# A change to a kernel

A Trainium2 kernel in raw Bass. Each change is traced through the code before it is run; then its result is given, and at the end why.

## The inputs

The reference program's inputs, by name, type and shape:

~~~text
x: float32 [4, 750, 128]
L0_tok_Wl: float32 [124, 128]
L0_tok_bl: float32 [124]
L0_tok_bias: float32 [128]
L0_tok_Wc: float32 [512, 128, 31]
L0_tok_bc: float32 [512]
L0_tok_W2: float32 [128, 512]
L0_tok_b2: float32 [128]
L0_attn_W_qkv: float32 [128, 192]
L0_attn_W_out: float32 [64, 128]
L0_attn_b_out: float32 [128]
L0_ffn_Wa: float32 [3, 160, 160]
L0_ffn_ba: float32 [3, 160]
L0_ffn_Ws: float32 [3, 160, 160]
L0_ffn_bs: float32 [3, 160]
L1_attn_k: float32 [8, 128, 60, 60]
L1_attn_v: float32 [8, 128, 60, 60]
L1_attn_w_qkvs: float32 [128, 128]
L1_attn_fc_w: float32 [128, 128]
L1_attn_fc_b: float32 [128]
L1_attn_gamma: float32 [128]
L1_attn_beta: float32 [128]
L1_ffn_router_w: float32 [64, 128]
L1_ffn_bias: float32 [64]
L1_ffn_shared_w_gate: float32 [2, 64, 128]
L1_ffn_shared_w_up: float32 [2, 64, 128]
L1_ffn_shared_w_down: float32 [2, 128, 64]
L1_ffn_w_gate: float32 [64, 64, 128]
L1_ffn_w_up: float32 [64, 64, 128]
L1_ffn_w_down: float32 [64, 128, 64]
~~~

## The kernel

This version passes the check below. Parts that the changes do not touch are left out, as marked.

~~~python
from contextlib import ExitStack, contextmanager
import numpy as np
import concourse.bass as bass
from concourse import mybir
F32 = mybir.dt.float32
F16 = mybir.dt.float16
ALU = mybir.AluOpType
ACT = mybir.ActivationFunctionType
AX = mybir.AxisListType.X
B, T_IN, C = 4, 750, 128
HEADS, TAPS = 4, 31
HID = 512
MC = HID // 128
T = T_IN - TAPS + 1
P = 120
# ... lines 16 to 18 left out
WT = 96
WIN = WT + TAPS - 1
ROW = HEADS * WIN
NW = 8
GW = 4
TP = NW * WT
KEYS = 7200
KW = 128
KT = KEYS // KW
TAIL = KEYS - KT * KW
CH = 4 * KW
NCH = KEYS // CH
TILES = KT + 1
CHUNKS = NCH + 1
MAXIMA = NCH * R + 1
E, FF, TOPK = 64, 64, 6
CAP = int(B * T * TOPK * 2.0 / E)
PAIRS = E // 2
NSEQ = PAIRS + 1
MT = 480
NMC = B * T // MT
ALLP = (PAIRS + 1) * NMC
SETS = 3
ASETS = 4
GSETS = 4
GATED = [[n for n in range(1, NSEQ) if n % GSETS == u] for u in range(GSETS)]
EPS = 1e-5
SELU_SCALE = 1.0507009873554804934193349852946
SELU_ALPHA = 1.6732632423543772848170429916717
W_SCALE = 256.0
X_SCALE = 16.0
A_SCALE = 4.0
NWP = 6
EV, OD = (TAPS + 1) // 2, TAPS // 2
XP = TP // 2
WPIECE = 2 * (EV // 2) * 128
DOWN, ATTN, MIX, MAX = "down", "attn", "mix", "max"
MIX_SPAN, ATTN_SPAN = (1, 43), (3, 48)
ATTN_STEPS = ([("stats", 0), ("norm", 0), ("transpose", 0), ("query", 0), ("value", 0), ("score", 0), ("turn", 0)]
              + [x for r in range(R - 1) for x in (("score", r + 1), ("weigh", r), ("turn", r + 1))]
              + [("weigh", R - 1), ("stats", 1), ("norm", 1), ("stats", 2), ("norm", 2), ("transpose", 1),
                 ("query", 1)])
MIX_STEPS = ([("logits", 0), ("logits", 1), ("taps", 0), ("taps", 1)]
             + [x for j in range(NW) for x in (("band", j), ("apply", j))] + [("split", 0)])
MIX_ALONE = ([("logits", 0), ("logits", 1), ("taps", 0), ("taps", 1), ("high", 0), ("low", 0), ("band", 0)]
             + [x for j in range(NW - 1) for x in (("band", j + 1), ("apply", j))]
# ... lines 65 to 71 stand in the diff
    first = [at for at in range(QUARTERS) if at % 12 in (1, 2, 3, 5, 6, 9, 10)]
    if b == B - 2:
        return list(zip(first, range(len(first))))
    if b != B - 1:
        return []
    times = sorted(list(range(QUARTERS - 2)) + [at for at in range(QUARTERS - 2) if at % 12 in (2, 6, 10)])
    return list(zip(times, range(len(first), R * NCH + 1)))
def max_slot(n):
    last = dict((k, at) for at, k in max_steps(B - 1))
    return 3 if last.get(n, 0) >= 6 and (n % 2 or n == R * NCH) else 2
def slot_before(n):
    return max([k for k in range(n) if max_slot(k) == max_slot(n)], default=None)
def side_steps(b):
    down = [(DOWN, b - 1, "h", k) for k in range(2)] if b else []
    attn = [(ATTN, b - 1, *x) for x in ATTN_STEPS] if b else []
    mix = [(MIX, b + 1, *x) for x in MIX_STEPS] if b + 1 < B else []
    steps = [(at, (MIX, 0, *x)) for at, x in WEIGHTS_AT.items()] if b == 0 else []
    if b == B - 1:
        steps.append((QUARTERS - 2, (MAX, 0, "shift", 0)))
    for row, (first, last) in ((mix, MIX_SPAN), (down + attn, ATTN_SPAN)):
        times = [LONG.get(x[2:], 1) for x in row]
        steps += [(first + sum(times[:n]) * (last - first) // sum(times), x) for n, x in enumerate(row)]
    return sorted(steps, key=lambda x: x[0])
def layer_order(b):
    steps = side_steps(b)
    for i in range(QUARTERS):
        yield i // 12, i // 4 % 3, i % 4, [n for at, n in max_steps(b) if at == i], [x for at, x in steps if at == i]
def shared_turns():
    turns, left, read = {}, {}, {"act_read": 0, "dve_read": 0}
    steps = [(MIX, 0, *x) for x in MIX_ALONE]
    for b in range(B + 1):
        for x in steps + [(DOWN, B - 1, "h", k) for k in range(2)] * (b == B):
            kind, at, what, k = x
            if what not in ("logits", "band", "apply", "h"):
                continue
            bank = 5 if kind == DOWN and at == B - 1 else 3
            if kind == MIX and at == 0:
                bank = ((1, 2) if what == "band" else (3, 0))[k % 2]
            reader = "act_read" if what == "band" else "dve_read"
# ... lines 111 to 116 left out
PAIR_S = {x: n + 1 for n, x in enumerate([("transpose", 0), ("value", 0)] + [("score", r) for r in range(R)]
                                         + [("transpose", 1)])}
PAIR_T = {x: n + 1 for n, x in enumerate([("query", 0)] + [x for r in range(R) for x in (("turn", r), ("weigh", r))]
# ... lines 120 to 123 left out
POST_STEPS = [("pe", "turn", 0, 1, 0), ("act", "turn", 0, 2, 3), ("pe", "turn", 1, 2, 3), ("act", "turn", 1, 3, 6),
              ("pe", "fc", 0, 3, 6), ("dve", "fc", 0, 4, 9), ("pe", "fc", 1, 4, 9), ("dve", "fc", 1, 5, 12),
              ("dve", "sum", 0, 6, 14), ("dve", "sum", 1, 7, 16), ("dve", "stats", 0, 8, 18), ("dve", "stats", 1, 9, 20),
              ("dve", "stats", 2, 10, 22), ("act", "norm", 0, 12, 25), ("act", "norm", 1, 13, 27),
              ("dve", "gamma", 0, 14, 29), ("dve", "gamma", 1, 15, 31), ("dve", "beta", 0, 16, 34),
              ("dve", "beta", 1, 17, 36), ("dve", "add", 0, 18, 38), ("dve", "add", 1, 19, 40),
              ("dve", "stats", 3, 20, 42), ("dve", "stats", 4, 21, 44), ("dve", "stats", 5, 22, 46),
              ("act", "norm", 2, 24, 49), ("act", "norm", 3, 25, 51), ("pe", "x", 0, 26, 53), ("act", "x", 0, 27, 56),
# ... lines 132 to 139 left out
END_STEPS = [("dve", "sum", 0, 0, 45), ("dve", "sum", 1, 0, 46), ("dve", "stats", 0, 0, 47), ("dve", "stats", 1, 0, 48),
             ("dve", "stats", 2, 0, 49), ("act", "norm", 0, 0, 51), ("act", "norm", 1, 0, 52), ("dve", "add", 0, 0, 53),
             ("dve", "add", 1, 0, 54), ("dve", "stats", 3, 0, 55), ("dve", "stats", 4, 0, 56),
             ("dve", "stats", 5, 1, 0), ("act", "norm", 2, 1, 4), ("act", "norm", 3, 1, 5), ("pe", "x", 0, 1, 7),
# ... lines 144 to 146 left out
SOLO_STEPS = ([("dve", "stats", 0, 1), ("dve", "stats", 1, 2), ("dve", "stats", 2, 2), ("act", "norm", 0, 4),
               ("act", "norm", 1, 5)]
              + [x for n, what in enumerate(("x", "query", "value")) for k in range(2)
# ... lines 150 to 174 left out
USE = {x: n + 1 for n, x in enumerate(beside(None, "pe"))}
# ... lines 176 to 179 left out
DONE = {x: n + 1 for n, x in enumerate(ITEMS)}
TURN = {x: n for n, x in enumerate(x for x in ITEMS if x[1] != "tail")}
# ... lines 182 to 191 left out
        before = self.base + self.n - first * per
# ... lines 193 to 213 left out
def tower(nc, d, out):
    ctx = ExitStack()
    with ctx:
        def sb(name, shape, dt=F32):
            return ctx.enter_context(nc.sbuf_tensor(name, shape, dt))
# ... lines 219 to 224 left out
        ident = sb("ident", [128, 128])
        ones = sb("ones", [128, 128])
        ones16 = sb("ones16", [128, 128], F16)
        causal = sb("causal", [P, P])
        before = sb("before", [P, P], F16)
        bc_sb = sb("bc_sb", [128, MC])
        tokb = sb("tokb", [128, 1])
        w2_sb = sb("w2_sb", [128, MC, C])
        rows = sb("rows", [P, 6, C])
        rw_sb = sb("rw_sb", [128, E])
        rb_sb = sb("rb_sb", [P, E])
# ... lines 236 to 241 left out
        stats = sb("stats", [P, R, 6])
# ... lines 243 to 284 left out
        taps = [gates32[0:WT, n * ROW:n * ROW + GW * HEADS * TAPS].rearrange("p (a k) -> p a k", k=TAPS) for n in range(2)]
        band = [gates32[0:WT, n * ROW:(n + 1) * ROW] for n in range(2)]
        xsum = gates32[:, 2 * ROW:2 * ROW + XP]
        region_c = Region(sb("region_c", [128, REGION_C]), REGION_C)
        wq_sb = region_c.take(128)[0:64]
        wk_sb = region_c.take(128)[0:64]
        wv_sb = region_c.take(128)[0:64]
        wo_sb = region_c.take(128)[0:64]
        w1_sb = region_c.take(128)
        fc_sb = region_c.take(128)
        region_c.at = 0
        xn = region_c.take(R, C)[0:P]
        yT = region_c.take(T)
        qg = region_c.take(T)
        v0 = region_c.take(R, C)[0:P]
        pr = region_c.take(T)[0:P]
        prT = region_c.take(T)[0:P]
        at_c = region_c.at
        region_c.at = 0
        wc_f = [region_c.take(WPIECE) for _ in range(2)]
        region_c.at = 0
        p_hi = [region_c.take(T, dtype=F16) for _ in range(2)]
        p_lo = [region_c.take(T, dtype=F16) for _ in range(2)]
        region_c.at = at_c
        even_sb = region_c.take(HALF + 1)
        z_even = region_c.take(HALF)
        z_odd = region_c.take(HALF)
        zn = region_c.take(HALF)
        bandT = [gates32[0:WIN, 2 * ROW:2 * ROW + HEADS * WT]]
        wq_sb = region_c.take(128)[0:64]
        wk_sb = region_c.take(128)[0:64]
        wv_sb = region_c.take(128)[0:64]
        wo_sb = region_c.take(128)[0:64]
        w1_sb = region_c.take(128)
        fc_sb = region_c.take(128)
        keys_at = region_c.at - 6 * 128
        ytmp = region_c.take(TP)
        xt = ytmp
        mask = region_c.take(2, TAPS)[0:WT]
        wmx = region_c.take(GW * HEADS)[0:WT]
        wsum = region_c.take(GW * HEADS)[0:WT]
        wrs = region_c.take(GW * HEADS)[0:WT]
# ... lines 327 to 332 stand in the diff
        xw += [region_k.take(C)[0:WIN] for _ in range(NBAND - 2)]
        assert region_k.at <= region_k.words
        region_c.at = keys_at
        kf = [region_c.take(CH) for _ in range(2)]
        region_c.at = keys_at + CH
        k16 = region_c.take(CH, dtype=F16)
        region_c.at = keys_at + 2 * CH
        vf = [region_c.take(CH) for _ in range(2)]
        kf_tail = region_c.take(TAIL)
        vf_tail = region_c.take(TAIL)
        region_c.at += -region_c.at % 8
        vt = [region_c.take(2, CH, dtype=F16) for _ in range(2)]
        vt_tail = region_c.take(2, KW, dtype=F16)
        k16 = [k16, vt[1][:, 0]]
        region_c.at = keys_at
        wf = [region_c.take(NSEQ * 128 // NWP) for _ in range(2)]
        region_c.at = 2 * T
        xnT = region_c.take(T)
        probs = region_c.take(R, E + 2)[0:P]
        rep = region_c.take(R, E + 2)[0:P]
        slot = rep
        top8 = region_c.take(R, 8)[0:P]
        top6 = region_c.take(R, 8)[0:P]
        msk = region_c.take(R, E, dtype=F16)[0:P]
        y0 = region_c.take(R, C)[0:P]
        gate2 = y0[:, :, 0:E]
        gate_t = region_c.take(T)[0:E]
        router_end = region_c.at
        shift = [region_c.take(R, P, dtype=F16)[0:P] for _ in range(2)]
        mxk = region_c.take(R, CHUNKS)[0:P]
        assert region_c.at <= keys_at
        region_c.at = 3 * T
        xn_l = region_c.take(R, C)[0:P]
        v0_l = region_c.take(R, C)[0:P]
        pr_l = region_c.take(T)[0:P]
        assert region_c.at <= router_end
        prT_l = xn_l.rearrange("p r c -> p (r c)")[:, 0:T]
        yT_l, qg_l = (gates32[:, n * T:(n + 1) * T] for n in range(2))
        region_c.at = 0
        region_k.at = KSET
        out_cm = region_k.take(MT)
        sg = [region_k.take(MT) for _ in range(SETS)]
        ac = [region_k.take(MT) for _ in range(ASETS)]
        a_hi = [region_k.take(MT, dtype=F16) for _ in range(ASETS)]
        a_lo = [region_k.take(MT, dtype=F16) for _ in range(ASETS)]
        fin = region_k.take(MT // P, C)[0:P]
        region_c.at = 0
# ... lines 380 to 386 stand in the diff
            s_full s_free t_full t_free nmax_ready norm_done var_ready rstd_ready q_hi_done q_done
            post_full post_free k16_in k16_ready first_ps first_free klo_ready v_split mx_ps mx_free shift_ready
            st_ps p_hi_ready exp_sum lo_ready pv_done acc_free rden_ready wf_done
            shifted_logits logits_exp msk_ready gates_ready gate_turned gates_out
            gate_ps up_ps up_free silu_done a_ready a_hi_ready a_lo_ready down_done
            out_cm_ready out_ps fin_ready fin_out""".split()
        s = {n: sem(n) for n in names}
        s_written = [sem(f"band_written{u}") for u in range(2)]
        s_wc = [sem(f"wc_in{u}") for u in range(2)]
        s_band = [sem(f"band_in{u}") for u in range(NBAND)]
        s_kf = [sem(f"kf_in{u}") for u in range(2)]
        s_vf = [sem(f"vf_in{u}") for u in range(2)]
        s_wf = [sem(f"wf_in{u}") for u in range(2)]
        s_tail = sem("tail_in")
        s_gt = [sem(f"gates_in{u}") for u in range(GSETS)]
        s_vt = [sem(f"v_turned{u}") for u in range(2)]
        s_vt_tail = sem("v_tail_turned")
        def bank(n, parts=128):
            return ps[0:parts, n]
        def two(n, parts=128):
            return ps[0:parts, n:n + 2, 0:HALF]
        def halves(ap):
            return ap.rearrange("p (a b) -> p a b", a=2)
        def band_taps(i):
            return bass.AP(tensor=band_dram.tensor, offset=i * ROW,
                           ap=[[NW * ROW + 1, WT], [WIN, GW * HEADS], [1, TAPS]])
        def taps_of(n):
            piece = wc_f[n % 2].rearrange("p (t c) -> p t c", c=128)
            return piece[:, 0:8], piece[:, 8:16]
        def product_bank(b, m, p):
            return (MC * b + m + p) % 2
        def attn_banks(b):
            return 4
        def band_buffer(b, j):
            if b == 0:
                return (j + 2) % NBAND, j // NBAND + 1
            return j % 2, 1 + NW // 2 * (b - 1) + j // 2 + 1
        def post_bank(b):
# ... lines 425 to 434 stand in the diff
        MIX_IN = 16 * (len(mix_loads) + 2)
        CONST_IN = 16 * (len(const_loads) + len(row_loads) + 1)
        block = ctx.enter_context(nc.Block())
        @block.sync
        def _(sp):
            sp.dma_start(xt, d["xT"][0]).then_inc(s["x_in"], 16)
            sp.dma_start(wl_sb[:], d["WlT"]).then_inc(s["mix_in"], 16)
            sp.dma_start(bl_sb, d["bl"].partition_broadcast(WT)).then_inc(s["mix_in"], 16)
            for dst, name in mix_loads:
                sp.dma_start(dst[:], d[name]).then_inc(s["mix_in"], 16)
# ... lines 445 to 454 stand in the diff
                            sp.wait_ge(s_written[k], 16 * (b + 1))
                    depth = 2 if b else NBAND
                    if j >= depth:
# ... lines 458 to 471 stand in the diff
                sp.wait_ge(s["v_split"], DONE[b, c])
                sp.dma_start_transpose(v_hi[b % 2][:, 4 * c:4 * c + 4, 0:C], vt[u][:, 0]).then_inc(s_vt[u], 16)
                sp.dma_start_transpose(v_lo[b % 2][:, 4 * c:4 * c + 4, :], vt[u][:, 1]).then_inc(s_vt[u], 16)
            def turn_tail(b):
                sp.wait_ge(s["v_split"], DONE[b, "tail"])
                sp.dma_start_transpose(v_hi[b % 2][:, KT:KT + 1, 0:C], vt_tail[:, 0]).then_inc(s_vt_tail, 16)
                sp.dma_start_transpose(v_lo[b % 2][:, KT:KT + 1, :], vt_tail[:, 1]).then_inc(s_vt_tail, 16)
            turns = list(TURN)
            def turn_of(n):
                b, c = turns[n]
                if n == 0:
                    sp.wait_ge(s["prod_full"], 3 * MC * B - 1)
                if (b, c) == (1, 0):
                    sp.wait_ge(s["shared_full"], len(SHARED))
                turn(b, c)
                if c == 0:
                    turn_tail(b)
            for b, c in ITEMS:
                if c == "tail":
                    if b:
                        sp.wait_ge(s["klo_ready"], 2 + DONE[b - 1, "tail"])
                        sp.wait_ge(s["v_split"], DONE[b - 1, "tail"])
                    sp.dma_start(kf_tail, d["k"][b, :, KT * KW:]).then_inc(s_tail, 16)
                    sp.dma_start(vf_tail, d["v"][b, :, KT * KW:]).then_inc(s_tail, 16)
                    continue
                n = TURN[b, c]
                u, at = n % 2, slice(c * CH, (c + 1) * CH)
                if n >= 2:
                    sp.wait_ge(s["klo_ready"], 2 + DONE[turns[n - 2]])
                elif n == 0:
                    sp.wait_ge(s["k16_ready"], NCH)
                else:
                    sp.wait_ge(s["first_ps"], R * NCH + 1)
                sp.dma_start(kf[u], d["k"][b, :, at]).then_inc(s_kf[u], 16)
                if n >= 2:
                    sp.wait_ge(s["v_split"], DONE[turns[n - 2]])
                sp.dma_start(vf[u], d["v"][b, :, at]).then_inc(s_vf[u], 16)
                if n >= 2:
# ... lines 510 to 519 left out
            def spread(c, n):
                u = n % GSETS
                if c or n > GSETS:
                    sp.wait_ge(s["gated_ready"], PAIRS * c + n - GSETS if n > GSETS
# ... lines 524 to 542 left out
        def _(pool):
# ... lines 544 to 548 left out
            g.memset(xsum, 0.0).then_inc(s["zero_ready"], 1)
# ... lines 550 to 555 left out
            g.memset(ones[:], 1.0).then_inc(s["ones_ready"], 1)
            pool.wait_ge(s["mix_in"], MIX_IN)
            pool.dma_start(wc_f[0], d["WcT"][0]).then_inc(s_wc[0], 16)
            own = Order(pool, s["pool_own"])
# ... lines 560 to 594 left out
            pool.wait_ge(s["wprod_ps"], 1)
# ... lines 596 to 598 left out
            for b in range(1, B):
                work = [(at + 0.25, "power", 3 * (b - 1) + x[3] + 1) for at, x in side_steps(b) if x[2] == "stats"]
# ... lines 601 to 624 left out
            def split(b, c):
# ... lines 626 to 629 left out
                pool.wait_ge(s["ones_ready"], 1)
# ... lines 631 to 642 left out
            for b, c in ITEMS:
# ... lines 644 to 663 left out
                if b >= 2:
                    tiles = [t for e, what, k, t, _ in POST_STEPS if (e, what) == ("dve", "stats") and k % 3 == 2]
                    for n, t in enumerate(tiles):
# ... lines 667 to 681 left out
            for n in range(ALLP):
                low_part(n, n % SETS)
                for k in range(2):
                    if (POST, B - 1, "stats", 3 * k + 2) in beside(B, "dve", pair=n):
                        power_of_variance(3 * B + 2 * (B - 1) + k + 1)
        @block.scalar
        def _(act):
            a = nc.scalar
            act.wait_ge(s["ones_ready"], 1)
            a.activation(warm[:], ones[:, 0:1], ACT.Exp).then_inc(s["warm_done"], 1)
            act.wait_ge(s["zero_ready"], 1)
            for n in range(2):
                act.dma_start(band_dram.rearrange("p i (a n) -> p i a n", a=2)[:, :, n],
                              xsum[0:WT, 0:ROW // 2].unsqueeze(1).broadcast_to((WT, NW, ROW // 2))
                              ).then_inc(s["zero_out"], 16)
            def mix(b, what, k):
                if what == "logits":
                    act.wait_ge(s["shifted"], 2 * b + k + 1)
                    a.activation(taps[k], taps[k], ACT.Exp).then_inc(s["exp_done"], 1)
                elif what == "taps":
                    act.wait_ge(s["zero_out"], 32)
                    act.wait_ge(s["w_ready"], 2 * b + k + 1)
                    act.dma_start(band_taps(GW * k), taps[k]).then_inc(s_written[k], 16)
                elif what == "band":
                    turn, bk = shared(b, what, k)
                    act.wait_ge(s["shared_full"], turn)
                    a.activation(bandT[k % 2 * (b == 0)], bank(bk, WIN)[:, 0:HEADS * WT], ACT.Copy
                                 ).then_inc(s["act_read"], 1)
                elif what == "split":
                    act.wait_ge(s["y_mixed"], b + 1)
                    y = ytmp.rearrange("p (n two) -> p n two", two=2)
                    for n, src in enumerate((y[:, :, 0], y[:, :, 1], xsum)):
# ... lines 714 to 728 left out
            def normalise(dst, src, n, rs=range(R)):
                act.wait_ge(s["rstd_ready"], n)
                for r in rs:
                    last = a.activation(dst[:, r, :], src[:, r, :], ACT.Identity, bias=nbias[:, r:r + 1],
# ... lines 733 to 735 left out
            def attn(b, what, k):
                bk = attn_banks(b)
                if what == "norm":
# ... lines 739 to 770 left out
            def weight_products():
                act.wait_ge(s["wprod_ps"], 1)
                for n, (dst, scale) in enumerate(((g0, 64 ** -0.5), (m0, 1.0), (g1, C ** -0.5), (m1, 1.0))):
                    last = a.activation(dst[:], bank(6)[:, 128 * n:128 * (n + 1)], ACT.Copy, scale=scale)
                last.then_inc(s["wprod_sb"], 1)
            for b in range(B):
                for m, p, quarter, early, steps in layer_order(b):
                    if (b, m, p, quarter) == (0, 1, 0, 0):
                        weight_products()
                    if quarter == 3:
# ... lines 781 to 797 left out
            def solo(b, what, k):
                half = slice(k * HALF, (k + 1) * HALF)
                n1 = min(k + 1, 4) * P if k < 4 else HALF
                if what == "norm":
# ... lines 802 to 832 left out
            def end(b, what, k):
                half = slice(k * HALF, (k + 1) * HALF)
                if what == "norm":
# ... lines 836 to 843 left out
            def post(b, what, k):
                bk = post_bank(b)
                half = slice(k * HALF, (k + 1) * HALF)
                if what == "norm":
# ... lines 848 to 914 left out
        def _(dve):
            v = nc.vector
            own = Order(dve, s["dve_own"])
            dve.wait_ge(s["mix_in"], MIX_IN)
            def mix(b, what, k):
                if what == "logits":
                    turn, bk = shared(b, what, k)
                    dve.wait_ge(s["shared_full"], turn)
                    n = GW * HEADS * TAPS
                    own.link(v.tensor_tensor(taps[k].rearrange("p (j h) k -> p j (h k)", j=GW),
# ... lines 925 to 927 left out
                    edge = taps[k][:, 0:HEADS] if k == 0 else taps[k][:, (GW - 1) * HEADS:]
                    own.link(v.tensor_tensor(edge, edge, mask[:, k:k + 1, :].broadcast_to((WT, HEADS, TAPS)),
                                             ALU.add))
                    own.link(v.tensor_reduce(wmx, taps[k], AX, ALU.max))
                    v.tensor_tensor(taps[k], taps[k], wmx.unsqueeze(2).broadcast_to((WT, GW * HEADS, TAPS)),
                                    ALU.subtract).then_inc(s["shifted"], 1)
                    dve.wait_ge(s["shifted"], 2 * b + k + 1)
                elif what == "taps":
                    dve.wait_ge(s["exp_done"], 2 * b + k + 1)
                    own.link(v.tensor_reduce(wsum, taps[k], AX, ALU.add))
                    own.link(v.reciprocal(wrs, wsum))
                    v.tensor_tensor(taps[k], taps[k], wrs.unsqueeze(2).broadcast_to((WT, GW * HEADS, TAPS)),
                                    ALU.mult).then_inc(s["w_ready"], 1)
                elif what == "apply":
                    turn, bk = shared(b, what, k)
                    dve.wait_ge(s["shared_full"], turn)
                    own.link(v.tensor_scalar(ytmp[:, k * WT:(k + 1) * WT], bank(bk)[:, 0:WT], tokb[:], None, ALU.add))
                    dve.sem_inc(s["dve_read"], 1)
                elif what == "split":
# ... lines 947 to 952 left out
                    for n, src in enumerate((y[:, :, 0], y[:, :, 1], xsum)):
# ... lines 954 to 956 left out
                elif what == "low":
                    dve.wait_ge(s["wc_hi_ready"], k + 1)
                    e, o = taps_of(k)
                    for p, src in enumerate((e, o[:, 0:8 - k % 2])):
# ... lines 961 to 975 left out
            def selu(b, m, odd, z):
                n = 2 * (MC * b + m) + odd
                bias = bc_sb[:, m:m + 1]
# ... lines 979 to 1004 left out
            def down(b, k):
                turn, bk = shared(b, "h", k, DOWN)
                dve.wait_ge(s["shared_full"], turn)
                own.link(v.tensor_tensor(h[:, b * R + 3 * k:b * R + 3 * k + 3, :],
                                         bank(bk, P)[:, 0:3 * C].rearrange("p (r c) -> p r c", c=C),
                                         rows[:, 0:1, :].broadcast_to((P, 3, C)), ALU.add))
                dve.sem_inc(s["dve_read"], 1)
            def statistics(src, n, parts=range(3)):
                for part in parts:
                    if part < 2:
                        for r in range(3 * part, 3 * part + 3):
                            last = v.bn_stats(stats[:, r, :], src[:, r, :])
# ... lines 1017 to 1022 left out
                    for r in range(R):
                        last = v.bn_aggr(mv[:, r, :], stats[:, r, :])
                    last.then_inc(s["var_ready"], 1)
                    dve.wait_ge(s["var_ready"], n)
            def attn(b, what, k):
                bk = attn_banks(b)
                x = h[:, b * R:(b + 1) * R, :]
                if (what, k) == ("stats", 0):
# ... lines 1031 to 1036 left out
                elif what == "score":
                    dve.wait_ge(s["s_full"], NS * b + PAIR_S[what, k])
                    diag = bank(bk + k // 3, P)[:, (k % 3) * P:(k % 3 + 1) * P]
                    own.link(v.tensor_tensor(diag, diag, causal[:], ALU.add))
# ... lines 1041 to 1043 left out
                    own.link(last)
                    own.link(v.tensor_reduce(nm[:, k:k + 1], mx2[:, 0:1 + k // 3], AX, ALU.max, negate=True))
                    dve.sem_inc(s["nmax_ready"], 1)
                elif what == "weigh":
                    own.link(v.tensor_reduce(den[:, k:k + 1], sums[:, k, 0:1 + k // 3], AX, ALU.add))
                    own.link(v.reciprocal(rden[:, k:k + 1], den[:, k:k + 1]))
                    dve.wait_ge(s["t_full"], NT * b + PAIR_T[what, k])
                    own.link(v.scalar_tensor_tensor(out=x[:, k, :], in0=bank(bk + 2, P)[:, 0:C],
                                                    scalar=rden[:, k:k + 1], in1=x[:, k, :],
                                                    op0=ALU.mult, op1=ALU.add))
                    dve.sem_inc(s["t_free"], 1)
                elif (what, k) == ("stats", 1):
                    own.link(v.tensor_tensor(x, x, rows[:, 1:2, :].broadcast_to((P, R, C)), ALU.add))
                    statistics(x, 3 * b + 2)
                elif (what, k) == ("stats", 2):
                    dve.wait_ge(s["norm_done"], 3 * b + 2)
                    own.link(v.tensor_tensor(x, x, xn, ALU.add))
                    statistics(x, 3 * b + 3)
                elif (what, k) == ("query", 1):
                    dve.wait_ge(s["q_hi_done"], b + 1)
                    own.link(v.tensor_tensor(halves(q_lo[:, b, :]), two(bk + 2), halves(q_hi[:, b, :]), ALU.subtract))
                    dve.sem_inc(s["t_free"], 1)
                    dve.sem_inc(s["q_done"], 1)
            def shifts(b):
                if b:
                    dve.wait_ge(s["mx_free"], 1 + MAXIMA * b)
                own.link(v.tensor_reduce(nm[:], mxk if b else mx0[:], AX, ALU.max, negate=True))
                v.tensor_tensor(shift[b % 2] if b else shift0[:], ident[0:P, 0:P].unsqueeze(1).broadcast_to((P, R, P)),
                                nm[:].unsqueeze(2).broadcast_to((P, R, P)), ALU.mult).then_inc(s["shift_ready"], 1)
            def first_maximum(n):
                dve.wait_ge(s["first_ps"], n + 1)
                if n == R * NCH:
                    v.tensor_reduce(mx0[:, :, 0], bank(3, P)[:, 0:R * TAIL].rearrange("p (r k) -> p r k", r=R), AX, ALU.max
                                    ).then_inc(s["first_free"], 1)
                    dve.wait_ge(s["first_free"], n + 1)
                    return
                dst = mx0[:, n % R, n // R + 1:n // R + 2]
                v.tensor_reduce(dst, bank(max_slot(n), P), AX, ALU.max).then_inc(s["first_free"], 1)
# ... lines 1082 to 1090 stand in the diff
                        product_done(b, m, p)
                    for n in early[1:]:
                        first_maximum(n)
                    for kind, at, what, k in steps:
                        if kind == MIX:
                            mix(at, what, k)
                        if kind == ATTN:
                            attn(at, what, k)
                        if kind == DOWN:
                            down(at, k)
                        if what == "shift":
                            shifts(0)
            def low_part(b, t, u, parts=KW):
                dve.wait_ge(s["exp_sum"], TILES * b + t + 1)
                v.tensor_tensor(halves(p_lo[u][0:parts]), two(2 * u, parts), halves(p_hi[u][0:parts]),
                                ALU.subtract).then_inc(s["lo_ready"], 1)
            def maximum_of(b, c, r):
                dve.wait_ge(s["mx_ps"], MAXIMA * (b - 1) + 1 + R * c + r + 1)
                v.tensor_reduce(mxk[:, r, c + 1:c + 2], bank(4, P), AX, ALU.max).then_inc(s["mx_free"], 1)
            def prepare(b, c, part):
                maximum_of(b, c, (0, 2, 3, 5)[part])
            def prepare_second(b, c, part):
                if part % 2 == 0:
                    maximum_of(b, c, (1, None, 4)[part])
            def prepare_tail(b):
                dve.wait_ge(s["mx_ps"], MAXIMA * (b - 1) + 1)
                v.tensor_reduce(mxk[:, :, 0], bank(4, P)[:, 0:R * TAIL].rearrange("p (r k) -> p r k", r=R),
                                AX, ALU.max).then_inc(s["mx_free"], 1)
            def step(kind, b, what, k):
                {SOLO: solo, END: end, POST: post}[kind](b, what, k)
            def solo(b, what, k):
                x = h[:, b * R:(b + 1) * R, :]
                if what == "stats":
                    statistics(x, 3 * b + 1, (k,))
                elif what == "score":
                    dve.wait_ge(s["post_full"], USE[SOLO, b, what, k])
                    n1 = (k + 1 if k < 4 else k - 2) * P
                    diag = bank(5, P)[:, n1 - P:n1]
                    own.link(v.tensor_tensor(diag, diag, causal[:], ALU.add))
# ... lines 1130 to 1143 left out
            def end(b, what, k):
                x, y = h[:, b * R:(b + 1) * R, :], xres[:, b * R:(b + 1) * R, :]
                xh, yh = (z[:, 3 * (k % 2):3 * (k % 2) + 3, :] for z in (x, y))
                if what == "sum":
                    own.link(v.tensor_tensor(xh, xh, rows[:, 1:2, :].broadcast_to((P, 3, C)), ALU.add))
                elif what == "stats":
# ... lines 1150 to 1159 left out
            def post(b, what, k):
# ... lines 1161 to 1169 left out
                elif what == "sum":
                    own.link(v.tensor_tensor(xh, xh, rows[:, 2:3, :].broadcast_to((P, 3, C)), ALU.add))
                elif what == "stats":
                    statistics(x if k < 3 else y, 3 * B + 2 * b + k // 3 + 1, (k % 3,))
                elif what in ("gamma", "beta"):
                    dve.wait_ge(s["norm_done"], 3 * B + 2 * b + 1)
                    n = 3 if what == "gamma" else 4
                    own.link(v.tensor_tensor(xh, xh, rows[:, n:n + 1, :].broadcast_to((P, 3, C)),
# ... lines 1178 to 1184 left out
                elif what == "logits":
                    dve.wait_ge(s["post_full"], USE[POST, b, what, k])
                    logits = bank(bk, P)[:, 0:R * E].rearrange("p (r e) -> p r e", e=E)
                    own.link(v.tensor_tensor(probs[:, :, 0:E], logits, rb_sb[:].unsqueeze(1).broadcast_to((P, R, E)),
# ... lines 1189 to 1268 left out
            def product(n, u, m, w, turn):
# ... lines 1270 to 1272 left out
                v.scalar_tensor_tensor(out=gated, in0=gated, scalar=A_SCALE / X_SCALE ** 2, in1=gt[w],
                                       op0=ALU.mult, op1=ALU.mult).then_inc(s["gated_ready"], 1)
                dve.wait_ge(s["silu_done"], n + 1)
                dve.wait_ge(s["gated_ready"], m)
                dve.wait_ge(s["down_done"], n + 1)
                v.tensor_tensor(ac[n % ASETS], sg[u], gated, ALU.mult).then_inc(s["a_ready"], 1)
                dve.wait_ge(s["a_ready"], n + 1)
                dve.sem_inc(s["up_free"], 1)
            def shared_product(n, u):
                dve.wait_ge(s["silu_done"], n + 1)
                dve.wait_ge(s["up_ps"], n + 1)
                dve.wait_ge(s["down_done"], n + 1)
                own.link(v.scalar_tensor_tensor(out=ac[n % ASETS], in0=sg[u], scalar=A_SCALE * 0.5 / X_SCALE,
                                                in1=bank(2 * u + 1)[:, 0:MT], op0=ALU.mult, op1=ALU.mult))
                dve.sem_inc(s["up_free"], 1)
                dve.sem_inc(s["a_ready"], 1)
            def chunk_done(c):
                dve.wait_ge(s["out_ps"], c + 1)
                dve.wait_ge(s["fin_out"], 16 * (c + 1))
                own.link(v.tensor_tensor(fin, bank(turn_bank(c), P).rearrange("p (r c) -> p r c", c=C),
                                         h[:, c * (MT // P):(c + 1) * (MT // P), :], ALU.add))
                dve.sem_inc(s["fin_ready"], 1)
            for n in range(ALLP):
                c, m = n // NSEQ, n % NSEQ
                if m == 0:
                    shared_product(n, n % SETS)
                else:
                    product(n, n % SETS, PAIRS * c + m, m % GSETS, len(GATED[m % GSETS]) * c + GATED[m % GSETS].index(m) + 1)
                if c and m == (6 if c < 3 else 8):
                    chunk_done(c - 1)
                for x in beside(B, "dve", pair=n):
                    step(*x)
            chunk_done(NMC - 1)
        @block.tensor
        def _(pe):
            mm = nc.tensor.matmul
            def mix(b, what, k):
                if (MIX, b, what, k) not in SHARED:
                    return
                _, bk, left, _ = SHARED[MIX, b, what, k]
                if what == "logits":
# ... lines 1314 to 1320 stand in the diff
                    pe.wait_ge(s[left[0]], left[1])
                if what == "logits":
                    for j in range(GW):
                        o = bank(bk, WT)[:, j * HEADS * TAPS:(j + 1) * HEADS * TAPS]
                        last = mm(o, xt[:, (GW * k + j) * WT:(GW * k + j + 1) * WT], wl_sb, start=True, stop=True)
                elif what == "band":
                    for g in range(HEADS):
                        last = nc.tensor.transpose(bank(bk, WIN)[:, g * WT:(g + 1) * WT],
# ... lines 1329 to 1334 stand in the diff
                last.then_inc(s["shared_full"], 1)
            def down(b, k):
                pe.wait_ge(s["z_ready"], 2 * MC * (b + 1))
                _, bk, left, _ = SHARED[DOWN, b, "h", k]
                if left:
                    pe.wait_ge(s[left[0]], left[1])
                for r in range(3):
                    t = (3 * k + r) * P
                    for m in range(MC):
                        last = mm(bank(bk, P)[:, r * C:(r + 1) * C], zz[:, m, t:t + P], w2_sb[:, m, :],
                                  start=(m == 0), stop=(m == MC - 1))
                last.then_inc(s["shared_full"], 1)
            def attn(b, what, k):
                bk = attn_banks(b)
                if what in ("stats", "norm"):
                    return
                if (what, k) in PAIR_S:
                    full = s["s_full"]
                    if NS * b + PAIR_S[what, k] > 1:
                        pe.wait_ge(s["s_free"], NS * b + PAIR_S[what, k] - 1)
                else:
                    full = s["t_full"]
                    if NT * b + PAIR_T[what, k] > 1:
                        pe.wait_ge(s["t_free"], NT * b + PAIR_T[what, k] - 1)
                if what == "transpose":
                    pe.wait_ge(s["norm_done"], 3 * b + 1 + 2 * k)
                    src = xn if k == 0 else xres[:, b * R:(b + 1) * R, :]
                    for r in range(R):
                        last = nc.tensor.transpose(bank(bk + r // 3)[:, (r % 3) * P:(r % 3 + 1) * P], src[:, r, :],
                                                   ident[0:P, 0:P])
                elif what == "query":
                    pe.wait_ge(s["s_free"], NS * b + PAIR_S["transpose", k])
                    for u in range(2):
                        last = mm(bank(bk + 2 + u)[:, 0:HALF], (g0, g1)[k][:], yT[:, u * HALF:(u + 1) * HALF],
                                  start=True, stop=True)
                elif what == "value":
                    for r in range(R):
                        last = mm(bank(bk + r // 3, P)[:, (r % 3) * C:(r % 3 + 1) * C], yT[:, r * P:(r + 1) * P],
# ... lines 1373 to 1381 left out
                elif what == "turn":
                    pe.wait_ge(s["s_free"], NS * b + PAIR_S["score", k])
                    for t in range(k + 1):
                        last = nc.tensor.transpose(bank(bk + 2 + t // 3, P)[:, (t % 3) * P:(t % 3 + 1) * P],
                                                   pr[:, t * P:(t + 1) * P], ident[0:P, 0:P])
# ... lines 1387 to 1408 left out
            def conv(b, m, p, quarter, early):
                n = (EV, OD, EV)[p]
                if quarter == 0:
# ... lines 1412 to 1420 left out
                if b == 0 and p == 0 and quarter == 2:
# ... lines 1422 to 1426 left out
                for j in range(4 * quarter, min(4 * quarter + 4, n)):
# ... lines 1428 to 1433 left out
                if quarter == 3:
# ... lines 1435 to 1437 left out
            pe.wait_ge(s["mix_in"], MIX_IN)
            pe.wait_ge(s["ones_ready"], 1)
            for what, k in MIX_ALONE:
                mix(0, what, k)
            def weight_products():
                pe.wait_ge(s["const_in"], CONST_IN)
                mm(bank(6)[:, 0:128], wq_sb, wk_sb, start=True, stop=True)
                mm(bank(6)[:, 128:256], wv_sb, wo_sb, start=True, stop=True)
                mm(bank(6)[:, 256:384], w1_sb, w1_sb, start=True, stop=True)
                mm(bank(6)[:, 384:512], w1_sb, fc_sb, start=True, stop=True).then_inc(s["wprod_ps"], 1)
            for b in range(B):
                for m, p, quarter, early, steps in layer_order(b):
                    conv(b, m, p, quarter, early)
                    if (b, m, p, quarter) == (0, 1, 0, 0):
                        weight_products()
                    if b == 0 and (m, p, quarter) == (MC - 1, 2, 3):
                        pe.wait_ge(s["wprod_sb"], 1)
# ... lines 1455 to 1463 left out
            def solo(b, what, k):
# ... lines 1465 to 1468 left out
                if what == "x":
                    pe.wait_ge(s["norm_done"], 3 * b + 1)
                    for r in range(3):
                        last = nc.tensor.transpose(bank(5)[:, r * P:(r + 1) * P], xn_l[:, 3 * k + r, :],
                                                   ident[0:P, 0:P])
# ... lines 1474 to 1483 left out
                elif what in ("front", "turn"):
                    first = 3 if what == "turn" and k >= 4 else 0
                    for t in range(first, 3 if what == "front" else k + 1):
                        last = nc.tensor.transpose(bank(5, P)[:, (t - first) * P:(t - first + 1) * P],
                                                   pr_l[:, t * P:(t + 1) * P], ident[0:P, 0:P])
# ... lines 1489 to 1493 left out
            def end(b, what, k):
# ... lines 1495 to 1498 left out
                if what == "x":
                    pe.wait_ge(s["norm_done"], 3 * b + 3)
                    for r in range(3):
                        last = nc.tensor.transpose(bank(5)[:, r * P:(r + 1) * P], xres[:, b * R + 3 * k + r, :],
                                                   ident[0:P, 0:P])
# ... lines 1504 to 1506 left out
            def post(b, what, k):
# ... lines 1508 to 1511 left out
                if what == "turn":
                    pe.wait_ge(s["acc_free"], 2 * (b + 1))
                    for r in range(3):
                        last = nc.tensor.transpose(bank(bk)[:, r * P:(r + 1) * P], y0[:, 3 * k + r, :],
                                                   ident[0:P, 0:P])
# ... lines 1517 to 1520 left out
                elif what == "x":
                    pe.wait_ge(s["norm_done"], 3 * B + 2 * b + 2)
                    for r in range(3):
                        last = nc.tensor.transpose(bank(bk)[:, r * P:(r + 1) * P], xres[:, b * R + 3 * k + r, :],
                                                   ident[0:P, 0:P])
# ... lines 1526 to 1537 left out
                elif what == "gates":
                    pe.wait_ge(s["gates_ready"], b + 1)
                    for r in range(3):
                        last = nc.tensor.transpose(bank(bk, E)[:, r * P:(r + 1) * P], gate2[:, 3 * k + r, :],
                                                   ident[0:P, 0:P])
# ... lines 1543 to 1647 left out
            def up(n):
# ... lines 1649 to 1652 left out
                for k, (wh, wl) in enumerate(((wg_hi, wg_lo), (wu_hi, wu_lo))):
# ... lines 1654 to 1668 left out
            def chunk_done(c):
                pe.wait_ge(s["out_cm_ready"], c + 1)
                for r in range(MT // P):
                    last = nc.tensor.transpose(bank(turn_bank(c), P)[:, r * C:(r + 1) * C], out_cm[:, r * P:(r + 1) * P],
                                               ident[:])
# ... lines 1674 to 1711 left out
def _laid_out(i):
# ... lines 1713 to 1717 left out
    d = {
        "xT": f([xp[b, LEFT:LEFT + TP].T for b in range(B)]),
        "xw": f([xp[b, WT * j:WT * j + WIN] for b in range(B) for j in range(NW)]),
        "WlT": f(np.asarray(i["L0_tok_Wl"]).T),
        "bl": f(i["L0_tok_bl"]).reshape(-1),
        "tok_bias": f(i["L0_tok_bias"]).reshape(-1, 1),
        "WcT": _pieces(np.asarray(i["L0_tok_Wc"])),
        "bc": f(np.asarray(i["L0_tok_bc"]).reshape(MC, 128).T),
        "W2T": f(np.asarray(i["L0_tok_W2"]).T.reshape(MC, 128, C).transpose(1, 0, 2)),
# ... lines 1727 to 1731 left out
        "W1": f(i["L1_attn_w_qkvs"]),
        "fcT": f(np.asarray(i["L1_attn_fc_w"]).T),
# ... lines 1734 to 1737 left out
        "rb": f(i["L1_ffn_bias"]).reshape(1, -1),
    }
    qkv = np.asarray(i["L0_attn_W_qkv"])
    for n, name in enumerate(("WqT", "WkT", "WvT")):
# ... lines 1742 to 1744 left out
    def projection(shared, experts):
        return pieces(np.concatenate([np.asarray(shared), np.asarray(experts)]).reshape(NSEQ * 128, C).T)
# ... lines 1747 to 1755 left out
    d["mask"] = f(np.stack([m[:, 0, 0], m[:, 1, GW - 1]], axis=1))
    d["ident"] = np.eye(128, dtype=np.float32)
    d["causal"] = np.triu(np.full((P, P), -1e30, np.float32), 1)
# ... lines 1759 to 1773 left out
~~~

## The check

Each version is built for the chip and then run in the instruction-level simulator with its race detector on. The run must end, and the outputs must be finite and agree with the reference within bounds. A version can fail by a data race, a semaphore race, a deadlock, NaN or inf, wrong values, a read of memory that it has not written, or a refusal by the build. The simulator fills memory that was never written with NaN and refuses most reads of bytes that still belong to an earlier tile.

## Change 1, to the kernel above

~~~diff
--- before.py
+++ after.py
@@ -65,7 +65,7 @@
              + [("apply", NW - 1), ("split", 0), ("high", 1), ("low", 1), ("sums", 0), ("sums", 1)])
 WEIGHTS_AT = {12 * (m - 1) + at: (what, 2 * m + half) for m in range(1, MC)
               for half in range(2) for at, what in ((4 * half, "high"), (4 * half + 1, "low"), (4 * half + 3, "sums"))}
-LONG = {("taps", 1): 4, ("stats", 0): 2, ("stats", 1): 3, ("stats", 2): 3}
+LONG = {("taps", 1): 4, ("stats", 0): 2, ("norm", 0): 2, ("stats", 1): 3, ("stats", 2): 2, ("norm", 2): 2}
 NBAND = 6
 QUARTERS = 3 * MC * 4
 def max_steps(b):
@@ -327,6 +327,8 @@
         wl_sb = region_c.take(HEADS * TAPS)
         bl_sb = region_c.take(HEADS * TAPS)[0:WT]
         xw = [region_c.take(C)[0:WIN] for _ in range(2)]
+        xw_more = sb("xw_more", [128, (NW - NBAND) * C])
+        xw_more = [xw_more[0:WIN, n * C:(n + 1) * C] for n in range(NW - NBAND)]
         region_k.at = zz_at
         bandT.append(region_k.take(HEADS * WT)[0:WIN])
         band += [region_k.take(ROW)[0:WT] for _ in range(NBAND - 2)]
@@ -380,7 +382,7 @@
         gt = [region_c.take(MT)] + [gates32[:, n * MT:(n + 1) * MT] for n in range(GSETS - 1)]
         gates_dram = nc.dram_tensor("gates_dram", [E, B * T], F32).ap()
         band_dram = nc.dram_tensor("band_dram", [WT, NW, HEADS * WIN], F32).ap()
-        names = """mix_in const_in ones_ready warm_done gated_ready dve_own pool_own wprod_ps wprod_sb zero_ready zero_out
+        names = """mix_in more_in const_in ones_ready warm_done gated_ready dve_own pool_own wprod_ps wprod_sb zero_ready zero_out
             x_in shifted exp_done w_ready y_mixed ysum_ready y_hi_done y_ready
             shared_full act_read dve_read wc_hi_ready wc_lo_ready wc_sum wc_sum_hi wc_ready
             prod_full prod_free zneg_ready zexp_done z_ready ones_columns
@@ -425,10 +427,10 @@
             return 5 if b + 1 < B else 7
         def shared(b, what, k, kind=MIX):
             return SHARED[kind, b, what, k][:2]
-        mix_loads = [(mask, "mask"), (ident, "ident"), (tokb, "tok_bias")]
+        mix_loads = [(mask, "mask"), (ident, "ident"), (tokb, "tok_bias"), (bc_sb, "bc")]
         const_loads = [
             (wq_sb, "WqT"), (wk_sb, "WkT"), (wv_sb, "WvT"), (wo_sb, "Wo"),
-            (w1_sb, "W1"), (fc_sb, "fcT"), (bc_sb, "bc"), (w2_sb, "W2T"), (causal, "causal"),
+            (w1_sb, "W1"), (fc_sb, "fcT"), (w2_sb, "W2T"), (causal, "causal"),
             (before, "before"), (rw_sb, "rwT"),
         ]
         row_loads = ["b2", "bo", "fcb", "gamma", "beta"]
@@ -445,10 +447,18 @@
             for j in range(NBAND):
                 u, _ = band_buffer(0, j)
                 sp.dma_start(xw[u], d["xw"][j]).then_inc(s_band[u], 16)
+            for j in range(NBAND, NW):
+                sp.dma_start(xw_more[j - NBAND], d["xw"][j]).then_inc(s["more_in"], 16)
             for b in range(B):
                 if b:
                     sp.wait_ge(s["y_ready"], 3 * b)
                     sp.dma_start(xt, d["xT"][b]).then_inc(s["x_in"], 16)
+                if b == 1:
+                    for dst, name in const_loads:
+                        sp.dma_start(dst[:], d[name]).then_inc(s["const_in"], 16)
+                    sp.dma_start(rb_sb[:], d["rb"].rearrange("a e -> (a e)").partition_broadcast(P)).then_inc(s["const_in"], 16)
+                    for n, name in enumerate(row_loads):
+                        sp.dma_start(rows[:, n, :], d[name].partition_broadcast(P)).then_inc(s["const_in"], 16)
                 for j in range(NW):
                     for k in range(2):
                         if j == (GW * k if b == 0 else 0):
@@ -458,14 +468,8 @@
                         sp.wait_ge(s["shared_full"], shared(b, "apply", j - depth)[0])
                     u, _ = band_buffer(b, j)
                     sp.dma_start(band[u], band_dram[:, j]).then_inc(s_band[u], 16)
-                    if b or j >= NBAND:
+                    if b:
                         sp.dma_start(xw[u], d["xw"][NW * b + j]).then_inc(s_band[u], 16)
-                if b == 0:
-                    for dst, name in const_loads:
-                        sp.dma_start(dst[:], d[name]).then_inc(s["const_in"], 16)
-                    sp.dma_start(rb_sb[:], d["rb"].rearrange("a e -> (a e)").partition_broadcast(P)).then_inc(s["const_in"], 16)
-                    for n, name in enumerate(row_loads):
-                        sp.dma_start(rows[:, n, :], d[name].partition_broadcast(P)).then_inc(s["const_in"], 16)
             sp.wait_ge(s["y_ready"], 3 * B)
             def turn(b, c):
                 u = TURN[b, c] % 2
@@ -1082,9 +1086,9 @@
             for what, k in MIX_ALONE:
                 mix(0, what, k)
             for b in range(B):
-                if b == 0:
-                    dve.wait_ge(s["const_in"], CONST_IN)
                 for m, p, quarter, early, steps in layer_order(b):
+                    if (b, m, p, quarter) == (0, 1, 0, 0):
+                        dve.wait_ge(s["const_in"], CONST_IN)
                     for n in early[:1]:
                         first_maximum(n)
                     if quarter == 3:
@@ -1314,7 +1318,9 @@
                     pe.wait_ge(s["x_in"], 16 * (b + 1))
                 elif what == "band":
                     u, n = band_buffer(b, k)
-                    pe.wait_ge(s_band[u], 32 * n)
+                    pe.wait_ge(s_band[u], 32 * n - 16 * (n > 1 and u < NW - NBAND))
+                    if b == 0 and k >= NBAND:
+                        pe.wait_ge(s["more_in"], 16 * (NW - NBAND))
                 elif what == "apply":
                     pe.wait_ge(s["act_read"], SHARED[MIX, b, "band", k][3])
                 if left:
@@ -1329,6 +1335,8 @@
                                                    band[u][:, g * WIN:(g + 1) * WIN], ident[0:WT, 0:WT])
                 else:
                     x, w = xw[band_buffer(b, k)[0]], bandT[k % 2 * (b == 0)]
+                    if b == 0 and k >= NBAND:
+                        x = xw_more[k - NBAND]
                     for g in range(HEADS):
                         rows32 = slice(32 * g, 32 * g + 32)
                         last = mm(ps[rows32, bk, 0:WT], x[:, rows32], w[:, g * WT:(g + 1) * WT], start=True, stop=True)
~~~

### Trace

1. Hunks in order.
 - `LONG`: the weights of stats/norm steps, so the times given by `side_steps`.
 - `xw_more`: a new SBUF tensor of [128, 256] F32, two views of [126, 128].
 - `names`: new semaphore `more_in`.
 - `mix_loads` gains `(bc_sb, "bc")`; `const_loads` loses it.
 - Sync queue: two new loads into `xw_more`; const, `rb` and row loads move from the end of trip b = 0 to the start of trip b = 1; for b = 0 the loop no longer loads `xw[u]` for j >= NBAND.
 - VectorE: the `const_in` wait moves to (0, 1, 0, 0).
 - TensorE "band": a new threshold on `s_band[u]`, plus a wait on `more_in`.
 - TensorE "apply": takes `xw_more[k - NBAND]` for b = 0, k >= 6.

2. `LONG`. `times = [LONG.get(x[2:], 1) for x in row]` only shifts when side steps fall, inside the same spans, and row order is kept by the increasing prefix sum. `layer_order` is read by every engine printed, and `shared_turns` builds turns from those same steps. With b = 0 nothing of ATTN runs (`if b else []`). This cannot act before the prologue `MIX_ALONE`. Left there.

3. `xw_more` space and shape. It adds 256 * 4 = 1024 bytes per partition; the total cannot be formed because many allocations are left out. Views are `[0:WIN, n*C:(n+1)*C]`, 126 partitions by 128 words, the same shape as `xw`. The loads for j = 6, 7 write both views. As a stationary operand `x[:, rows32]` is [126, 32], SBUF, legal for TensorE.

4. `more_in`. Increments: 2 loads * 16 = 32. Wait: `16 * (NW - NBAND)` = 32, the full total. The Trainium skill's DMA page says only the full count means all data landed; 32 here can only be met by both loads complete. The wait stands at "band" k = 6 and 7, and "apply" of the same k follows on the same TensorE stream. Closed.

5. `mix_in` and `const_in` counts. `MIX_IN = 16 * (len(mix_loads) + 2)` = 16 * 6 = 96; increments are wl, bl and four `mix_loads`, 96. `CONST_IN` = 16 * (10 + 5 + 1) = 256; increments 10 + 1 + 5 loads, 256. `bc_sb` is read by `selu` on VectorE, which waited `MIX_IN` at its start. Both agree.

6. Does the moved const block form a cycle? On the sync queue it now follows `sp.wait_ge(s["y_ready"], 3 * b)` with b = 1, so 3. `MIX_ALONE` holds ("split", 0), run before the b loop, so by the `3 * b` pattern those three come from batch 0's prologue. The consumers of `const_in` shown, VectorE at (0,1,0,0) and `weight_products` at (0,1,0,0), come after the prologue. So no cycle by itself, provided the prologue finishes.

7. `s_band` by hand, batch 0. `band_buffer(0, j)` returns `(j + 2) % NBAND, j // NBAND + 1` with NBAND = 6:
 - j = 0: u = 2, n = 1; j = 1: u = 3, n = 1; j = 4: u = 0, n = 1; j = 5: u = 1, n = 1.
 - j = 6: u = (8) % 6 = 2, n = 2; j = 7: u = 3, n = 2.
 Increments: the preload for j < 6 gives 16 to each u; `sp.dma_start(band[u], band_dram[:, j])` gives 16 for each j. After j = 0 `s_band[2]` = 32, which fits the wait 32 * 1 - 0 = 32.

8. For j = 6 the sync queue waits for apply 0, then loads `band[2]`, +16, giving 48. The `xw[u]` load is now under `if b:`, so it adds nothing; the `xw_more` loads increment `more_in`, not `s_band`. Total for u = 2 in batch 0: 16 + 16 + 16 = 48.

9. TensorE at band 6: `pe.wait_ge(s_band[u], 32 * n - 16 * (n > 1 and u < NW - NBAND))`. NW - NBAND = 2, u = 2, and 2 < 2 is false, so the subtraction is 0 and the threshold is 64. Question: can a later increment raise `s_band[2]` from 48 to 64? For b >= 1 `band_buffer` returns `j % 2`, so only u = 0 and 1 are touched. No printed line increments `s_band[2]` again. The same holds for u = 3 at j = 7: 48 against 64.

10. Where this stands in program order. `MIX_ALONE` runs band 0, then band j+1 and apply j; band 6 comes after band 5 and apply 4. The earlier waits are all n = 1 and satisfied at 32. At band 6 TensorE stops, never reaching apply 5 to 7. VectorE then waits for `shared_full` of apply 5, ScalarE for that of band 6, "split" is not reached, `y_ready` does not reach 3, and the sync queue halts at b = 1. Everything is stuck, on any schedule.

11. The other side of the same condition. For b = 1, j = 0: u = 0, n = 1 + 0 + 0 + 1 = 2, threshold 64 - 16 = 48. `s_band[0]` holds 32 from j = 4 and gains 16 from band and 16 from xw, so 48 can be met by a mix of the two DMAs' partial increments, before both have landed. The DMA page's warning on two DMAs sharing one semaphore applies. That would be a race, but it lies in batch 1, behind the stop of step 10.

12. Weighing. The correction is applied to buffers 0 and 1, whereas batch 0's j = 6, 7 use buffers 2 and 3 because of the `+ 2`. The unreachable 64 at band 6 is certain and is met in the prologue; the early 48 for batch 1 is never reached. The build-space question is small and unsettled. The forecast is a deadlock with TensorE waiting on `s_band[2]`.

Verdict before the run: it deadlocks (chance of passing: 2 in 100).

### Result

The version deadlocked.

~~~text
DeadlockException: Deadlock detected!
simulate(): machine quiescent with 18 timeline(s) still parked — deadlock:
  core 0 I-10488: parked on SemWait { wait: SyncWait { sync_type: semaphore, id: 187, ant_name: Some("band_in2"), wait_mode: sem_ge_imm, wait_value: Some(64), wait_reg: None }, receive_overhead_ns: 12 }
  core 0 I-1248: parked on SemWait { wait: SyncWait { sync_type: semaphore, id: 124, ant_name: Some("wc_lo_ready"), wait_mode: sem_ge_imm, wait_value: Some(2), wait_reg: None }, receive_overhead_ns: 8 }
  core 0 I-2668: parked on SemWait { wait: SyncWait { sync_type: semaphore, id: 120, ant_name: Some("shared_full"), wait_mode: sem_ge_imm, wait_value: Some(14), wait_reg: None }, receive_overhead_ns: 8 }
[cut]
~~~

## Trying a fix

Steps 9 and 10 found it: the message's `band_in2` wait for 64 is TensorE's band 6, where only 48 can arrive. Step 11's wait for 48 on `s_band[0]` is the same slip. Only batch 0's `k >= NBAND` omits an `xw` increment, so the subtraction belongs there.

~~~diff
--- before.py
+++ after.py
@@ -1319,5 +1319,5 @@
                 elif what == "band":
                     u, n = band_buffer(b, k)
-                    pe.wait_ge(s_band[u], 32 * n - 16 * (n > 1 and u < NW - NBAND))
+                    pe.wait_ge(s_band[u], 32 * n - 16 * (b == 0 and k >= NBAND))
                     if b == 0 and k >= NBAND:
                         pe.wait_ge(s["more_in"], 16 * (NW - NBAND))
~~~

Bands 6 and 7 of batch 0 now wait for 48 on buffers 2 and 3, the full sum of three DMAs. Buffers 0 and 1 hold 32 after batch 0 and gain 32 per use, so 32 * n is exact from batch 1 on. `more_in` guards the other operand. What remains is a fault the stop hid: a left-out reader of the constants, now loaded later, or the altered `LONG` order. Both seem less likely than a pass. Chance of passing: 84 in 100.

The patched version passed the check.

The pass confirms that batch 0's allowance removes the stop and that the counts of the later batches can be met; the patched version was not run on a chip. It cures the fault and gives up no part of the change. From batch 1 on it raises the waits on buffers 0 and 1 back to the full count, which is order that the reads need. The printed lines show no other count to mend. The moved constant loads, the moved `const_in` wait and the new `LONG` weights passed with the rest, but no run tested them alone.

## Why change 1 failed

A wait above every increment that can reach its semaphore cannot end, and one below the full total can end before the data has landed. The first rule stopped this run: `u < NW - NBAND` names buffers 0 and 1, while the `+ 2` in `band_buffer` gives bands 6 and 7 of batch 0 buffers 2 and 3. Before the change every reuse of a buffer, in any batch, brought one `band` load and one `xw` load, so `32 * n` was exact. A chip would hang too; the Trainium skill's page on debugging hangs lists unsatisfiable semaphore waits as a cause.

The trace in hindsight. The forecast was right, by the real cause; steps 7 to 9 decided it, and they hold. Step 2 overstates one thing on which nothing rests: in the printed lines only ScalarE, VectorE and TensorE read `layer_order`, while GpSimd reads `side_steps` and the sync queue reads neither. Step 6 takes three `y_ready` increments per batch from the `3 * b` pattern, since the incrementing lines are left out. Step 3 leaves the space sum open; the build that reached simulation closes it. Step 11's second fault follows from the code but was not run: the deadlock came first, and in the patched version the term is 0 for b = 1, which gives 64.

To carry over. When a load moves off a per-buffer semaphore, list the exact buffer indices and trips that lose an increment, rotation offset included, and recount each wait's total for those and for the buffers whose count did not change.
